# A change to a kernel

A Trainium2 kernel in Tile for eight cores. Each change is traced through the code before it is run; then its result is given, and at the end why.

## The inputs

From the reference program:

~~~python
kernel_name = 'mk_seq_postln_d1_jaxref_r4_28171b'
~~~

The reference program's inputs, by name, type and shape, before any split over the cores:

~~~text
L0_attn_x: bfloat16 [8, 512, 512]
L0_attn_W: bfloat16 [512, 512]
L0_attn_target_W: bfloat16 [512, 512]
L0_attn_delta_W: bfloat16 [512, 512]
L0_ffn_W_syn: bfloat16 [2048, 512]
L0_ffn_b_syn: bfloat16 [2048]
L0_ffn_W_out: bfloat16 [512, 2048]
L0_ffn_b_out: bfloat16 [512]
L0_ffn_gamma: bfloat16 [512]
L0_ffn_beta: bfloat16 [512]
~~~

## The kernel

This version passes the check below. Parts that the changes do not touch are left out, as marked.

~~~python
from concourse import mybir
import concourse.bass as bass
from concourse.masks import make_identity
ALU = mybir.AluOpType
AF = mybir.ActivationFunctionType
AX = mybir.AxisListType
ET = mybir.EngineType
f16 = mybir.dt.float16
bf16 = mybir.dt.bfloat16
f32 = mybir.dt.float32
i32 = mybir.dt.int32
i16 = mybir.dt.int16
ALL = [list(range(8))]
NSYN = 2048
CENTER = 199.5
LT_INIT = -(NSYN - CENTER)
EPS = 1e-5
ZQ = 1.2965
SLOPE = 1.0 / 352.6
SPAN = 64.0
def input_shard_spec():
    r = ("core_a", "core_b", "hbm")
    return {
        "L0_attn_x": (r, None, None),
        "L0_attn_W": (r, None),
        "L0_attn_delta_W": (r, None),
        "L0_ffn_W_syn": (r, None),
        "L0_ffn_W_out": (None, r),
    }
class Plan:
    LAT = 0.13
    def __init__(self):
        self.ops = []
        self.writer = {}
        self.readers = {}
    def add(self, eng, dur, fn, r=(), w=(), pri=0.0, after=0.0):
        i = len(self.ops)
        deps = set()
        for k in r:
            if k in self.writer:
                deps.add(self.writer[k])
            self.readers.setdefault(k, []).append(i)
        for k in w:
            if k in self.writer:
                deps.add(self.writer[k])
            deps.update(self.readers.get(k, ()))
            self.writer[k] = i
            self.readers[k] = []
        deps.discard(i)
        self.ops.append(dict(eng=eng, dur=dur, fn=fn, deps=deps, pri=pri, after=after))
    def order(self):
        n = len(self.ops)
        done, start, need = [None] * n, [None] * n, [0] * n
# ... lines 54 to 61 left out
        free, seq = {}, []
# ... lines 63 to 84 left out
    def emit(self, fill):
        seq = self.order()
        last = 0.0
        for i in seq:
            o = self.ops[i]
            if o["eng"] == PEE:
                fill(last, self.start[i], i)
                last = self.start[i] + o["dur"]
            if o["fn"] is not None:
                o["fn"]()
DVE, ACT, POOL, PEE, SP = "DVE", "ACT", "POOL", "PE", "SP"
MM = 0.263
TR = 0.066
CFG = {'priA': [-27.9, -25.28, -2.83, -2.79], 'priC': [-4.59, -6.29, -0.34, -2.03, -4.52, -2.32, -4.65, -3.67], 'priZ': [-6.39, -5.01, -5.05, -0.55, 0.11, -2.88, -3.77, -0.08], 'pri': [-0.63, -0.83, 0.92, 4.59], 'cnt': ['DADDD', 'AADAD', 'ADAAD', 'AADAD'], 'y': ['POOL', 'DVE', 'POOL', 'POOL'], 'hid': [('DVE', 'POOL'), ('POOL', 'DVE'), ('DVE', 'DVE'), ('DVE', 'DVE')], 'ev': [('ACT', 'ACT'), ('ACT', 'ACT'), ('ACT', 'ACT'), ('ACT', 'ACT')], 'ln': ['ACT', 'ACT', 'DVE', 'DVE'], 'fix': 1.4}
def kernel(tc, ins, outs):
    nc = tc.nc
    V, S, G, PE = nc.vector, nc.scalar, nc.gpsimd, nc.tensor
    x, W, dW = ins["L0_attn_x"], ins["L0_attn_W"], ins["L0_attn_delta_W"]
    Wsyn, Wout = ins["L0_ffn_W_syn"], ins["L0_ffn_W_out"]
    bsyn, bout = ins["L0_ffn_b_syn"], ins["L0_ffn_b_out"]
    gamma, beta = ins["L0_ffn_gamma"], ins["L0_ffn_beta"]
    out = outs[0]
    P = Plan()
    add = P.add
    with (
        tc.tile_pool(name="cst", bufs=1) as cst,
        tc.tile_pool(name="ps", bufs=1, space=bass.MemoryType.PSUM) as psp,
    ):
        def sb(name, shape, dt):
            return cst.tile(shape, dt, name=name)
        totS = sb("totS", [128, 8, 2], f32)
        totO = sb("totO", [128, 8, 2], f32)
        ST = sb("ST", [128, 8, 4, 64], f16)
        WS = [sb(f"WS{j}", [128, 8, 4, 128], f16) for j in range(2)]
        WO = sb("WO", [128, 8, 2, 512], f16)
        og = [sb(f"og{t}", [128, 8, 512], bf16) for t in range(4)]
        fl4 = lambda a: a[:].rearrange("p r a b -> p r (a b)")
        shared = [totS[:], totO[:], fl4(ST), fl4(WS[0]), fl4(WS[1]), fl4(WO)] + [o[:] for o in og]
        sname = ["totS", "totO", "ST", "WS0", "WS1", "WO", "og0", "og1", "og2", "og3"]
        pzb = [psp.tile([128, 2, 512], f32, name=f"pz{i}") for i in range(2)]
        ptb = [psp.tile([128, 1024], f16, name=f"pt{i}") for i in range(2)]
        pob = [psp.tile([128, 512], f32, name=f"po{i}") for i in range(2)]
        with (
            tc.manual_schedule(engines={ET.PE, ET.Activation, ET.DVE, ET.Pool}),
            tc.collective(replica_groups=ALL, shared_outs=shared, sems=10) as cc,
        ):
            sems = list(cc.sems)
            def gather(i, src, skey, us, pri):
                def f():
                    inc = cc.remote_dma_broadcast_einops(shared[i], src, remote_sem=sems[i], repeat="R p f -> S p R f")
                    cc.wait_inc(sems[i], inc, acquire=[shared[i]])
                add(POOL, 0.06, f, r=[skey], w=["trig" + sname[i]], pri=pri, after=0.4)
                add("DMA", us, None, r=["trig" + sname[i]], w=[sname[i]], pri=pri, after=1.3)
            def load(name, shape, dt, src, us, pri, view=None, r=()):
                t = sb(name, shape, dt) if shape else None
                dst = t[:] if view is None else (view(t) if shape else view)
                add(ACT, 0.06, lambda: nc.scalar.dma_start(out=dst, in_=src), r=r, w=["ld" + name], pri=pri, after=1.1)
                add("DMA", us, None, r=["ld" + name], w=[name], pri=pri, after=0.9)
                return t
            wa = load("wa", [64, 512], bf16, W[:, :], 0.2, -80)
            wd = load("wd", [64, 512], bf16, dW[:, :], 0.2, -79)
            ws = load("ws", [128, 2, 512], bf16, Wsyn[:, :].rearrange("(j p) d -> p j d", p=128), 0.8, -78)
            xs = sb("xs", [128, 4, 512], bf16)
            xv = x[0, :, :].rearrange("(t p) i -> p t i", p=128)
            load("xs0", None, None, xv[:, 0:2, :], 0.8, -77, xs[:, 0:2, :])
            bsr = load("bsr", [1, 8, 2, 128], bf16, bsyn[:].unsqueeze(0), 0.02, -76, lambda t: t[:].rearrange("o r j p -> o (r j p)"))
            def late_loads():
                load("xs1", None, None, xv[:, 2:4, :], 0.8, -29.5, xs[:, 2:4, :], r=["partSb"])
                wo = load("wo", [128, 4, 256], bf16, Wout[:, :].rearrange("(k p) n -> p k n", p=128), 0.8, -29.4, r=["partSb"])
                bsq = load("bsq", [128, 16], bf16, bsyn[:].rearrange("(p f) -> p f", p=128), 0.06, -29.3, r=["partSb"])
                return wo, bsq
            def last_loads():
                bor = load("bor", [1, 512], bf16, bout[:].unsqueeze(0), 0.02, -2, r=["sq0"])
                gam = load("gam", [128, 512], bf16, gamma[:].unsqueeze(0).broadcast_to([128, 512]), 0.4, -2, r=["sq0"])
                bet = load("bet", [128, 512], bf16, beta[:].unsqueeze(0).broadcast_to([128, 512]), 0.4, -2, r=["sq0"])
                return bor, gam, bet
            idh = sb("idh", [128, 128], f16)
            idb = sb("idb", [128, 128], bf16)
            ones1 = sb("ones1", [1, 128], bf16)
# ... lines 164 to 170 left out
            kk2 = sb("kk2", [128, 3], f32)
            add(ACT, 1.3, lambda: S.preload_act_table_set("sqrt_and_others"), pri=-50)
            add(POOL, 1.6, lambda: make_identity(nc, idh[:]), w=["idh"], pri=-50)
            def consts():
                V.memset(onesf[:], 1.0)
                V.memset(epst[:], EPS)
                V.memset(cbias[:], LT_INIT / 128)
                V.memset(fcst[:, 0:1], 16384.0)
                V.memset(fcst[:, 1:2], 8192.0)
                V.memset(fcst[:, 2:3], 1641.0)
                V.memset(ones1[:], 1.0)
                V.memset(kk2[:, 1:2], -SPAN)
                for k in range(8):
                    V.memset(iot[:, k:k + 1], k - 3.5)
            add(DVE, 0.9, consts, w=["fcst", "cbias", "ones1", "onesf", "epst", "iot", "kk2c"], pri=-50)
            add(DVE, 0.11, lambda: V.tensor_copy(idb[:], idh[:]), r=["idh"], w=["idb"], pri=-40)
            junk = sb("junk", [128, 2048], f16)
            partS = sb("partS", [128, 2], f32)
            partO = sb("partO", [128, 2], f32)
            add(DVE, 0.6, lambda: V.tensor_reduce(partS[:, 0:1], ws[:, 0, :], AX.X, ALU.add, apply_absolute_value=True), r=["ws"], w=["partSa"], pri=-30)
            add(ACT, 0.62, lambda: S.activation(junk[:, 0:512], ws[:, 1, :], AF.Abs, accum_out=partS[:, 1:2]), r=["ws"], w=["partSb"], pri=-30)
            add(POOL, 0.0, None, r=["partSa", "partSb"], w=["partS"], pri=-30)
            gather(0, partS[:], "partS", 0.03, -30)
            wo, bsq = late_loads()
            wsT = psp_bf(pzb[0], bf16)
            def tr_ws():
                for j in range(2):
                    for k in range(4):
                        PE.transpose(wsT[:, (j * 4 + k) * 128:(j * 4 + k + 1) * 128], ws[:, j, k * 128:(k + 1) * 128], idb[:])
            add(PEE, 0.85, tr_ws, r=["ws", "idb"], w=["pz0"], pri=-29)
            wsum = sb("wsum", [64, 512], f16)
            add(DVE, 0.34, lambda: V.tensor_tensor(wsum[:], wa[:], wd[:], ALU.add), r=["wa", "wd"], w=["wsum"], pri=-29)
            stl = sb("stl", [128, 256], f16)
            def tr_w():
                for k in range(4):
                    PE.transpose(ptb[0][:, k * 64:(k + 1) * 64], wsum[:, k * 128:(k + 1) * 128], idh[0:64, 0:64])
            add(PEE, 0.4, tr_w, r=["wsum", "idh"], w=["pt0"], pri=-28)
            add(ACT, 0.3, lambda: S.copy(stl[:], ptb[0][:, 0:256]), r=["pt0"], w=["stl"], pri=-28)
            gather(2, stl[:], "stl", 1.46, -28)
            xT = sb("xT", [128, 4, 4, 128], bf16)
            for h in range(2):
                pk = f"pt{1 - h}"
                pb = psp_bf(ptb[1 - h], bf16)
                def tr_x(h=h, pb=pb):
                    for tt in range(2):
                        for k in range(4):
                            PE.transpose(pb[:, (tt * 4 + k) * 128:(tt * 4 + k + 1) * 128], xs[:, 2 * h + tt, k * 128:(k + 1) * 128], idb[:])
                add(PEE, 0.6, tr_x, r=[f"xs{h}", "idb"], w=[pk], pri=[-27.5, -20][h])
                add(DVE, 0.6, lambda h=h, pb=pb: V.tensor_copy(xT[:, 2 * h:2 * h + 2, :, :].rearrange("p t k n -> p (t k n)"), pb[:, :]), r=[pk], w=[f"xT{h}"], pri=[-27.5, -20][h])
            def scales(tot, tkey, nm, pri):
                ps = pzb[1][:, 1, 0:16] if nm == "S" else ptb[1][:].bitcast(f32)[:, 0:16]
                pkey = "pz1S" if nm == "S" else "pt1"
                add(PEE, 0.14, lambda: PE.matmul(ps, lhsT=onesf[:], rhs=tot[:].rearrange("p r f -> p (r f)"), start=True, stop=True), r=[tkey, "onesf"], w=[pkey], pri=pri)
                sm, th, nth, sc = (sb(a + nm, [128, 1], f32) for a in ("sm", "th", "nth", "sc"))
                add(DVE, 0.08, lambda: V.tensor_reduce(sm[:], ps, AX.X, ALU.add), r=[pkey], w=["sm" + nm], pri=pri)
                inv = 1.0 / (NSYN * 512)
                def f():
                    V.tensor_scalar(th[:], sm[:], 0.5 * inv, 0.5e-8, ALU.mult, ALU.add)
                    V.tensor_scalar(nth[:], sm[:], -0.5 * inv, -0.5e-8, ALU.mult, ALU.add)
                    V.tensor_scalar(sc[:], sm[:], inv, None, ALU.mult)
                add(DVE, 0.21, f, r=["sm" + nm], w=["sc" + nm], pri=pri)
                return th, nth, sc
            def quantise(src, skey, n, nm, sk, sck, pri):
                th, nth, sc = sk
                neg, pos, q = (sb(a + nm, [128, n], f16) for a in ("neg", "pos", "q"))
                d = 0.45 if n == 512 else 0.72
                add(DVE, d, lambda: V.tensor_scalar(neg[:], src, nth[:], sc[:], ALU.is_lt, ALU.mult), r=[skey, sck], w=["neg" + nm], pri=pri)
                add(DVE, d, lambda: V.tensor_scalar(pos[:], src, th[:], sc[:], ALU.is_gt, ALU.mult), r=[skey, sck], w=["pos" + nm], pri=pri)
                add(DVE, d * 0.8, lambda: V.tensor_tensor(q[:], pos[:], neg[:], ALU.subtract), r=["neg" + nm, "pos" + nm], w=["q" + nm], pri=pri)
                return q
            scS = scales(totS, "totS", "S", -26)
            qs = []
            for j in range(2):
                q = quantise(wsT[:, j * 512:(j + 1) * 512], "pz0", 512, f"s{j}", scS, "scS", [-26, -24.5][j])
                qs.append(q)
                gather(3 + j, q[:], f"qs{j}", 2.92, -26)
            sqa = sb("sqa", [128, 3], f32)
            add(ACT, 0.62, lambda: S.activation(junk[:, 0:512], qs[0][:], AF.Square, scale=1.0 / 16.0, accum_out=sqa[:, 0:1]), r=["qs0"], w=["sq0"], pri=-5)
            add(ACT, 0.62, lambda: S.activation(junk[:, 0:512], qs[1][:], AF.Square, scale=1.0 / 16.0, accum_out=sqa[:, 1:2]), r=["qs1"], w=["sq1"], pri=-5)
            add(ACT, 0.3, lambda: S.activation(junk[:, 0:16], bsq[:], AF.Square, scale=1.0 / (NSYN ** 0.5), accum_out=sqa[:, 2:3]), r=["bsq"], w=["sq2"], pri=-5)
            add(PEE, 0.1, lambda: PE.matmul(pzb[1][:, 1, 32:35], lhsT=onesf[:], rhs=sqa[:], start=True, stop=True), r=["sq0", "sq1", "sq2", "onesf"], w=["pz1V"], pri=-5)
            var0, sig, k1 = (sb(a, [128, 1], f32) for a in ("var0", "sig", "k1"))
            add(DVE, 0.08, lambda: V.tensor_reduce(var0[:], pzb[1][:, 1, 32:35], AX.X, ALU.add), r=["pz1V"], w=["var0"], pri=-5)
            add(ACT, 0.1, lambda: S.activation(sig[:], var0[:], AF.Sqrt), r=["var0"], w=["sig"], pri=-5)
            def kconst():
                V.tensor_scalar(k1[:], sig[:], ZQ, None, ALU.mult)
                V.tensor_scalar(kk2[:, 0:1], sig[:], -SPAN * SLOPE, None, ALU.mult)
                V.tensor_scalar(kk2[:, 2:3], sig[:], -SLOPE, None, ALU.mult)
# ... lines 259 to 263 left out
            fjunk = sb("fjunk", [128, NSYN], f16)
            def small(shape=(128, 1), dt=f32):
                uid[0] += 1
                return sb(f"sm_{uid[0]}", list(shape), dt), f"sm_{uid[0]}"
            def ln_stats(src, skey, pri):
                st, kst = small((128, 6))
                mv, kmv = small((128, 2))
                rs, krs = small()
                add(DVE, 0.6, lambda: V.bn_stats(st[:], src), r=[skey], w=[kst], pri=pri)
                add(DVE, 0.075, lambda: V.bn_aggr(mv[:], st[:]), r=[kst], w=[kmv], pri=pri - 0.01)
                sd, ksd = small()
                add(ACT, 0.19, lambda: S.activation(sd[:], mv[:, 1:2], AF.Sqrt, bias=epst[:]), r=[kmv, "epst"], w=[ksd], pri=pri - 0.01)
                add(DVE, 0.075, lambda: V.reciprocal(rs[:], sd[:]), r=[ksd], w=[krs], pri=pri - 0.01)
                return mv, kmv, rs, krs
            def neg_mean(mv, kmv, rs, krs, pri):
                nm, knm = small()
                add(DVE, 0.13, lambda: V.tensor_scalar(nm[:], mv[:, 0:1], rs[:], -1.0, ALU.mult, ALU.mult), r=[kmv, krs], w=[knm], pri=pri - 0.01)
                return nm, knm
# ... lines 282 to 285 left out
            for t in range(4):
                pri = CFG["priA"][t]
                y, yk = pob[t == 1], f"po{int(t == 1)}"
                def mmA(t=t, y=y):
                    for k in range(4):
                        PE.matmul(y[:], lhsT=xT[:, t, k, :], rhs=ST[:, :, k, :], start=(k == 0), stop=False)
                        PE.matmul(y[:, k * 128:(k + 1) * 128], lhsT=xT[:, t, k, :], rhs=idb[:], start=False, stop=(k == 3))
                add(PEE, 4 * MM + 4 * TR, mmA, r=[f"xT{t // 2}", "ST", "idb"], w=[yk], pri=pri)
                phase[len(P.ops) - 1] = 1
                mv, kmv, rs, krs = ln_stats(y[:], yk, pri)
                nm, knm = neg_mean(mv, kmv, rs, krs, pri)
                add(ACT, 0.66, lambda t=t, y=y, rs=rs, nm=nm: S.activation(x1[t][:], y[:], AF.Identity, scale=rs[:], bias=nm[:]), r=[yk, krs, knm], w=[f"x1_{t}"], pri=pri)
                pk = f"pt{t % 2}"
                def tr1(t=t):
                    for k in range(4):
                        PE.transpose(ptb[t % 2][:, k * 128:(k + 1) * 128], x1[t][:, k * 128:(k + 1) * 128], idh[:])
                add(PEE, 0.28, tr1, r=[f"x1_{t}", "idh"], w=[pk], pri=pri)
                add(DVE, 0.33, lambda t=t: V.tensor_copy(x1T[t][:].rearrange("p k n -> p (k n)"), ptb[t % 2][:, 0:512]), r=[pk], w=[f"x1T_{t}"], pri=pri)
                add(POOL, 1.1, lambda t=t: G.tensor_tensor(xb[t][:], x1[t][:], bet[:], ALU.add), r=[f"x1_{t}", "bet"], w=[f"xb_{t}"], pri=5 + t)
            add(DVE, 0.6, lambda: V.tensor_reduce(partO[:, 0:1], wo[:, 0:2, :], AX.XY, ALU.add, apply_absolute_value=True), r=["wo", "x1T_1"], w=["partOa"], pri=-2.2)
            add(ACT, 0.62, lambda: S.activation(junk[:, 0:512], wo[:, 2:4, :].rearrange("p k n -> p (k n)"), AF.Abs, accum_out=partO[:, 1:2]), r=["wo", "x1T_1"], w=["partOb"], pri=-2.2)
            add(POOL, 0.0, None, r=["partOa", "partOb"], w=["partO"], pri=-2.2)
            gather(1, partO[:], "partO", 0.03, -2.2)
            woT = psp_bf(pob[1], bf16)
            def tr_wo():
                for k in range(4):
                    for j in range(2):
                        PE.transpose(woT[:, j * 512 + k * 128:j * 512 + (k + 1) * 128], wo[:, k, j * 128:(j + 1) * 128], idb[:])
            add(PEE, 0.85, tr_wo, r=["wo", "idb"], w=["po1"], pri=-2.2)
            scO = scales(totO, "totO", "O", -2)
            q = quantise(woT[:, :], "po1", 1024, "o", scO, "scO", -2)
            gather(5, q[:], "qo", 5.83, -2)
            grp = lambda ap: ap.rearrange("p (g f) -> p g f", f=2)
            zb = [sb(f"z{t}", [128, NSYN], f16) for t in range(4)]
            mb = [sb(f"m{t}", [128, NSYN], f16) for t in range(4)]
            hTb = [sb(f"hT{i}", [128, 16, 128], f16) for i in range(2)]
            zs_all = []
            for t in range(4):
                zs, kzs = small((128, 2))
                zs_all.append((zs, kzs))
            order = [(0, 0), (0, 1), (1, 0), (1, 1), (2, 0), (2, 1), (3, 0), (3, 1)]
            for n, (t, j) in enumerate(order):
                i = n % 2
                pk = [f"pz{i}a", f"pz{i}b"] + ([] if n > 1 else ["pz0"] if n == 0 else ["pz1S", "pz1V"])
                pb = pzb[i]
                def mmB(t=t, j=j, pb=pb):
                    for b in range(2):
                        PE.matmul(pb[:, b, :], lhsT=ones1[:], rhs=bsr[:, 4 * b:4 * b + 4, j, :], start=True, stop=False)
                def mmC(t=t, j=j, pb=pb):
                    for k in range(4):
                        for b in range(2):
                            PE.matmul(pb[:, b, :], lhsT=x1T[t][:, k, :], rhs=WS[j][:, 4 * b:4 * b + 4, k, :], start=False, stop=(k == 3))
                pri = CFG["priC"][n]
                add(PEE, 2 * MM, mmB, r=["bsr", "ones1"], w=pk, pri=pri)
                phase[len(P.ops) - 1] = 1
                add(PEE, 8 * MM, mmC, r=[f"x1T_{t}", f"WS{j}"], w=pk, pri=pri)
                phase[len(P.ops) - 1] = 1
                zs, kzs = zs_all[t]
                add(ACT, 1.0, lambda t=t, j=j, pb=pb, zs=zs: S.activation(zb[t][:, j * 1024:(j + 1) * 1024], pb[:].rearrange("p b n -> p (b n)"), AF.Copy, accum_out=zs[:, j:j + 1]), r=pk, w=[f"z{t}_{j}", kzs + str(j)], pri=CFG["priZ"][n])
            for t in range(4):
                pri = CFG["pri"][t]
                z, msk = zb[t], mb[t]
                zr = [f"z{t}_0", f"z{t}_1"]
                mk = f"m{t}"
# ... lines 350 to 353 left out
                add(DVE, 0.13, lambda st=st, zm=zm: V.tensor_scalar(st[:, 2:3], zm[:], 1.0 / NSYN, k1[:], ALU.mult, ALU.add), r=[kzm, "k1"], w=[kst + "t"], pri=pri - 0.5)
                def count(s, ks, how, pri=pri, z=z, msk=msk, zr=zr, mk=mk):
                    if how == "A":
                        raw, kraw = small()
                        add(ACT, 2.0, lambda: S.activation(junk[:], z[:], AF.Sign, scale=-1.0, bias=s[:, 2:3], accum_out=raw[:]), r=zr + [ks + "t"], w=[kraw], pri=pri)
                        add(DVE, 0.07, lambda: V.tensor_scalar(s[:, 3:4], raw[:], 0.5, LT_INIT + NSYN / 2, ALU.mult, ALU.add), r=[kraw], w=[ks + "e"], pri=pri - 0.5)
                    elif how == "P":
                        add(DVE, 0.66, lambda: V.tensor_scalar(msk[:], z[:], s[:, 2:3], None, ALU.is_lt), r=zr + [ks + "t"], w=[mk], pri=pri)
                        def fold():
                            for c in range(16):
                                PE.matmul(pob[1][:, 0:128], lhsT=idh[:], rhs=msk[:, c * 128:(c + 1) * 128], start=(c == 0), stop=(c == 15))
                        add(PEE, 16 * TR, fold, r=[mk, "idh"], w=["po1"], pri=pri)
                        add(ACT, 0.32, lambda: S.activation(junk[:, 0:128], pob[1][:, 0:128], AF.Identity, bias=cbias[:], accum_out=s[:, 3:4]), r=["po1", "cbias"], w=[ks + "e"], pri=pri)
                    else:
                        add(DVE, 1.2, lambda: V.tensor_scalar(msk[:], z[:], s[:, 2:3], LT_INIT, ALU.is_lt, ALU.add, accum_out=s[:, 3:4]), r=zr + [ks + "t"], w=[ks + "e", mk], pri=pri)
                count(st, kst, CFG["cnt"][t][0])
                for it in range(4):
                    ns, kns = small((128, 6))
                    if it == 0:
                        add(DVE, 0.13, lambda ns=ns, st=st: V.scalar_tensor_tensor(ns[:, 2:3], st[:, 3:4], kk2[:, 2:3], st[:, 2:3], ALU.mult, ALU.add), r=[kst + "t", kst + "e", "k1"], w=[kns + "t"], pri=pri - 0.5)
                        def bracket(st=st):
                            V.tensor_tensor(st[:, 0:2], st[:, 2:4], kk2[:, 0:2], ALU.add)
                            V.tensor_tensor(st[:, 4:6], st[:, 2:4], kk2[:, 0:2], ALU.subtract)
                        add(DVE, 0.14, bracket, r=[kst + "t", kst + "e", "k1"], w=[kst + "b"], pri=pri - 0.2)
                    up, kup = small((128, 1), i32)
                    spri = pri - 0.5 if it > 0 else pri - 0.2
                    add(DVE, 0.07, lambda up=up, st=st: V.tensor_scalar(up[:], st[:, 3:4], 0.0, None, ALU.is_lt), r=[kst + "e"], w=[kup], pri=spri)
                    dst = grp(ns[:])[:, 0:3:2, :]
                    add(DVE, 0.07, lambda dst=dst, st=st: V.tensor_copy(dst, grp(st[:, 0:4])), r=[kst + "t", kst + "e", kst + "b"], w=[kns + "b"], pri=spri + 0.01)
                    add(DVE, 0.075, lambda dst=dst, st=st, up=up: V.copy_predicated(dst, up[:].unsqueeze(2).broadcast_to([128, 2, 2]), grp(st[:, 2:6])), r=[kst + "t", kst + "e", kst + "b", kup], w=[kns + "b"], pri=spri)
                    if it > 0:
                        df, kdf = small((128, 2))
                        rc, krc = small()
                        u, ku = small()
                        add(DVE, 0.07, lambda df=df, ns=ns: V.tensor_tensor(df[:], ns[:, 0:2], ns[:, 4:6], ALU.subtract), r=[kns + "b"], w=[kdf], pri=spri)
                        add(DVE, 0.075, lambda rc=rc, df=df: V.reciprocal(rc[:], df[:, 1:2]), r=[kdf], w=[krc], pri=spri)
                        add(DVE, 0.13, lambda u=u, df=df, rc=rc, ns=ns: V.scalar_tensor_tensor(u[:], df[:, 0:1], rc[:], ns[:, 1:2], ALU.mult, ALU.mult), r=[kdf, krc, kns + "b"], w=[ku], pri=spri)
                        add(DVE, 0.07, lambda ns=ns, u=u: V.tensor_tensor(ns[:, 2:3], ns[:, 0:1], u[:], ALU.subtract), r=[kns + "b", ku], w=[kns + "t"], pri=spri)
                    if it == 3:
                        e2, ke2 = small((128, 2))
                        inw, kin = small((128, 2), i32)
                        ev = grp(ns[:])[:, 0:3:2, 1]
                        add(DVE, 0.07, lambda e2=e2, ev=ev: V.tensor_tensor(e2[:], ev, ev, ALU.mult), r=[kns + "b"], w=[ke2], pri=spri + 0.01)
                        add(DVE, 0.07, lambda e2=e2, inw=inw: V.tensor_scalar(inw[:], e2[:], 16.0, None, ALU.is_le), r=[ke2], w=[kin], pri=spri + 0.01)
                        add(DVE, 0.075, lambda ns=ns, inw=inw: V.copy_predicated(ns[:, 2:3], inw[:, 0:1], ns[:, 0:1]), r=[kin, kns + "b"], w=[kns + "t"], pri=spri)
                        add(DVE, 0.075, lambda ns=ns, inw=inw: V.copy_predicated(ns[:, 2:3], inw[:, 1:2], ns[:, 4:5]), r=[kin, kns + "b"], w=[kns + "t"], pri=spri)
                    st, kst = ns, kns
                    count(st, kst, CFG["cnt"][t][it + 1])
                cand, kcand = small((128, 8))
                T, kT = small()
                cj, kcj = small((128, 8))
                okr, kok = small()
                flg, kflg = small((1, 1), i32)
# ... lines 407 to 409 left out
                add(DVE, 0.07, lambda flg=flg: V.tensor_scalar(flg[:], pob[1][0:1, 0:1], 127.5, None, ALU.is_lt), r=["po1"], w=[kflg], pri=pri - 0.4)
                R, kR = small()
                add(DVE, 0.07, lambda R=R: V.memset(R[:], 0.0), w=[kR], pri=-4)
                def repair(z=z, R=R, flg=flg, t=t):
                    used = [z, R, flg, fcur, fstp, fthr, fraw, fsgn, fbit, fjunk, fcst]
                    fsem = tc.alloc_semaphore(f"fix{t}")
# ... lines 416 to 447 left out
                for h in range(2):
                    eng = he[h]
                    hs = slice(h * 1024, (h + 1) * 1024)
                    add(eng, 0.57 if eng == DVE else 2.0, lambda z=z, msk=msk, eng=eng, hs=hs: (V if eng == DVE else G).tensor_tensor(msk[:, hs], z[:, hs], msk[:, hs], ALU.mult), r=zr + [mk], w=[mk + str(h)], pri=pri - 0.3)
                    def trh(h=h, msk=msk):
                        for c in range(8):
                            PE.transpose(ptb[h][:, c * 128:(c + 1) * 128], msk[:, (h * 8 + c) * 128:(h * 8 + c + 1) * 128], idh[:])
                    add(PEE, 8 * TR, trh, r=[mk + str(h), "idh"], w=[f"pt{h}"], pri=pri - 0.5)
                    ee = CFG["ev"][t][h]
                    add(ee, 0.9 if ee == ACT else 0.6, lambda h=h, hT=hT, ee=ee: (S.copy if ee == ACT else V.tensor_copy)(hT[:, h * 8:(h + 1) * 8, :].rearrange("p c n -> p (c n)"), ptb[h][:]), r=[f"pt{h}"], w=[kh + str(h)], pri=pri - 0.5)
                def mmD0(o=o, t=t):
                    PE.matmul(o, lhsT=ones1[:], rhs=bor[:], start=True, stop=False)
                    for k in range(4):
                        PE.matmul(o[:, k * 128:(k + 1) * 128], lhsT=x1T[t][:, k, :], rhs=idh[:], start=False, stop=False)
                def mmD(h, o=o, hT=hT, t=t):
                    for c in range(8 * h, 8 * h + 8):
                        PE.matmul(o, lhsT=hT[:, c, :], rhs=WO[:, c % 8, c // 8, :], start=False, stop=(c == 15))
                add(PEE, MM + 4 * TR, mmD0, r=["bor", f"x1T_{t}", "idh", "ones1"], w=[ok], pri=pri - 0.6)
                add(PEE, 8 * MM, lambda mmD=mmD: mmD(0), r=[kh + "0", "WO"], w=[ok], pri=pri - 0.5)
                add(PEE, 8 * MM, lambda mmD=mmD: mmD(1), r=[kh + "1", "WO"], w=[ok], pri=pri - 0.5)
                lp = pri - 0.4
                mv, kmv, rs, krs = ln_stats(o, ok, lp)
                g2, kg = sb(f"g2_{t}", [128, 512], f16), f"g2_{t}"
                r2, kr = sb(f"r2_{t}", [128, 512], f16), f"r2_{t}"
                if CFG["ln"][t] == DVE:
                    add(DVE, 0.7, lambda g2=g2, o=o, mv=mv: V.scalar_tensor_tensor(g2[:], o, mv[:, 0:1], gam[:], ALU.subtract, ALU.mult), r=[ok, kmv, "gam"], w=[kg], pri=lp)
                    add(DVE, 0.66, lambda r2=r2, g2=g2, rs=rs, t=t: V.scalar_tensor_tensor(r2[:], g2[:], rs[:], xb[t][:], ALU.mult, ALU.add), r=[kg, krs, f"xb_{t}"], w=[kr], pri=lp)
                else:
                    nm, knm = neg_mean(mv, kmv, rs, krs, lp)
                    w2, kw = sb(f"w2_{t}", [128, 512], f16), f"w2_{t}"
                    add(ACT, 0.66, lambda w2=w2, o=o, rs=rs, nm=nm: S.activation(w2[:], o, AF.Identity, scale=rs[:], bias=nm[:]), r=[ok, krs, knm], w=[kw], pri=lp)
                    add(POOL, 1.1, lambda g2=g2, w2=w2: G.tensor_tensor(g2[:], w2[:], gam[:], ALU.mult), r=[kw, "gam"], w=[kg], pri=pri - 0.5)
                    add(POOL, 1.1, lambda r2=r2, g2=g2, t=t: G.tensor_tensor(r2[:], g2[:], xb[t][:], ALU.add), r=[kg, f"xb_{t}"], w=[kr], pri=pri - 0.5)
                mv, kmv, rs, krs = ln_stats(r2[:], kr, lp)
                ob = sb(f"ob{t}", [128, 512], bf16)
                add(DVE, 0.32, lambda ob=ob, r2=r2, mv=mv, rs=rs: V.tensor_scalar(ob[:], r2[:], mv[:, 0:1], rs[:], ALU.subtract, ALU.mult), r=[kr, kmv, krs], w=[f"ob{t}"], pri=lp)
                gather(6 + t, ob[:], f"ob{t}", 2.92, pri - 0.6)
                add(SP, 0.06, lambda t=t: nc.sync.dma_start(out=out[:, t * 128:(t + 1) * 128, :].rearrange("r p d -> p r d"), in_=og[t][:]), r=[f"og{t}"], w=[f"st{t}"], pri=pri, after=0.9)
                add("DMA", 3.15, None, r=[f"st{t}"], w=[f"out{t}"], pri=pri, after=0.9)
            seen = [0]
            def fill(a, b, i):
                seen[0] += i in phase
                if 0 < seen[0] < len(phase):
                    return
                early = seen[0] == 0
                d = 0.213 if early and a < 6 else 0.14
                n = int((0.85 if early else 0.6) * (b - a) / d) if b - a > 0.4 else 0
                dst = pzb[0][:, 1, 0:256] if early else pob[0][:, 0:256]
                for _ in range(min(n, 200)):
                    PE.matmul(dst, lhsT=dz[:, 0:128], rhs=dz[:, 0:256], start=True, stop=True)
            P.emit(fill)
def psp_bf(tile, dt):
    ap = tile[:]
    if len(ap.shape) == 3:
        ap = ap.rearrange("p a b -> p (a b)")
    return ap.bitcast(dt)[:, 0:1024]
~~~

## The check

Each version is built for the chip and then run in the instruction-level simulator with its race detector on. The run must end, and the outputs must be finite and agree with the reference within bounds. A version can fail by a data race, a semaphore race, a deadlock, NaN or inf, wrong values, a read of memory that it has not written, or a refusal by the build. The simulator fills memory that was never written with NaN and refuses most reads of bytes that still belong to an earlier tile. Tile gives a tile its slot at its first write; tiles of one tag take their slots in the order in which the code first writes them, while other ready work may be reordered; a deadlock over slots is found when the kernel is built. The race detector takes semaphore waits and drains, with what follows from them, as order. Queue order serves between TensorE's matmuls and transposes, except in the row-tile case below; on another engine it does not order a compute instruction's write after an earlier compute instruction's read, whatever the distance. It also counts as data races, when nothing orders them, two engines on one PSUM bank and 32-partition quadrant, reads included; two matmuls from different row tiles of one tiling mode into one bank and quadrant; and two Pool instructions in which different Q7 cores both read or both write the same 16 partitions, the cores being counted from each operand's start partition. A wait on an engine's compute instruction covers its earlier compute instructions. Most reads of SBUF or PSUM bytes last written under another tensor's name are refused, padding included.

## Change 1, to the kernel above

~~~diff
--- before.py
+++ after.py
@@ -17,7 +17,8 @@
 EPS = 1e-5
 ZQ = 1.2965
 SLOPE = 1.0 / 352.6
-SPAN = 64.0
+SPAN = 32.0
+DZ = 480
 def input_shard_spec():
     r = ("core_a", "core_b", "hbm")
     return {
@@ -26,6 +27,7 @@
         "L0_attn_delta_W": (r, None),
         "L0_ffn_W_syn": (r, None),
         "L0_ffn_W_out": (None, r),
+        "L0_ffn_b_syn": (r,),
     }
 class Plan:
     LAT = 0.13
@@ -115,18 +117,18 @@
         totS = sb("totS", [128, 8, 2], f32)
         totO = sb("totO", [128, 8, 2], f32)
         ST = sb("ST", [128, 8, 4, 64], f16)
-        WS = [sb(f"WS{j}", [128, 8, 4, 128], f16) for j in range(2)]
+        WS = [sb(f"WS{j}", [128, 8, 4, 64], f16) for j in range(4)]
         WO = sb("WO", [128, 8, 2, 512], f16)
         og = [sb(f"og{t}", [128, 8, 512], bf16) for t in range(4)]
         fl4 = lambda a: a[:].rearrange("p r a b -> p r (a b)")
-        shared = [totS[:], totO[:], fl4(ST), fl4(WS[0]), fl4(WS[1]), fl4(WO)] + [o[:] for o in og]
-        sname = ["totS", "totO", "ST", "WS0", "WS1", "WO", "og0", "og1", "og2", "og3"]
+        shared = [totS[:], totO[:], fl4(ST), fl4(WO)] + [fl4(w) for w in WS] + [o[:] for o in og]
+        sname = ["totS", "totO", "ST", "WO", "WS0", "WS1", "WS2", "WS3", "og0", "og1", "og2", "og3"]
         pzb = [psp.tile([128, 2, 512], f32, name=f"pz{i}") for i in range(2)]
         ptb = [psp.tile([128, 1024], f16, name=f"pt{i}") for i in range(2)]
         pob = [psp.tile([128, 512], f32, name=f"po{i}") for i in range(2)]
         with (
             tc.manual_schedule(engines={ET.PE, ET.Activation, ET.DVE, ET.Pool}),
-            tc.collective(replica_groups=ALL, shared_outs=shared, sems=10) as cc,
+            tc.collective(replica_groups=ALL, shared_outs=shared, sems=12) as cc,
         ):
             sems = list(cc.sems)
             def gather(i, src, skey, us, pri):
@@ -147,12 +149,11 @@
             xs = sb("xs", [128, 4, 512], bf16)
             xv = x[0, :, :].rearrange("(t p) i -> p t i", p=128)
             load("xs0", None, None, xv[:, 0:2, :], 0.8, -77, xs[:, 0:2, :])
-            bsr = load("bsr", [1, 8, 2, 128], bf16, bsyn[:].unsqueeze(0), 0.02, -76, lambda t: t[:].rearrange("o r j p -> o (r j p)"))
+            bcol = load("bcol", [128, 2], bf16, bsyn[:].rearrange("(j p) -> p j", p=128), 0.1, -76)
             def late_loads():
                 load("xs1", None, None, xv[:, 2:4, :], 0.8, -29.5, xs[:, 2:4, :], r=["partSb"])
                 wo = load("wo", [128, 4, 256], bf16, Wout[:, :].rearrange("(k p) n -> p k n", p=128), 0.8, -29.4, r=["partSb"])
-                bsq = load("bsq", [128, 16], bf16, bsyn[:].rearrange("(p f) -> p f", p=128), 0.06, -29.3, r=["partSb"])
-                return wo, bsq
+                return wo
             def last_loads():
                 bor = load("bor", [1, 512], bf16, bout[:].unsqueeze(0), 0.02, -2, r=["sq0"])
                 gam = load("gam", [128, 512], bf16, gamma[:].unsqueeze(0).broadcast_to([128, 512]), 0.4, -2, r=["sq0"])
@@ -191,13 +192,7 @@
             add(ACT, 0.62, lambda: S.activation(junk[:, 0:512], ws[:, 1, :], AF.Abs, accum_out=partS[:, 1:2]), r=["ws"], w=["partSb"], pri=-30)
             add(POOL, 0.0, None, r=["partSa", "partSb"], w=["partS"], pri=-30)
             gather(0, partS[:], "partS", 0.03, -30)
-            wo, bsq = late_loads()
-            wsT = psp_bf(pzb[0], bf16)
-            def tr_ws():
-                for j in range(2):
-                    for k in range(4):
-                        PE.transpose(wsT[:, (j * 4 + k) * 128:(j * 4 + k + 1) * 128], ws[:, j, k * 128:(k + 1) * 128], idb[:])
-            add(PEE, 0.85, tr_ws, r=["ws", "idb"], w=["pz0"], pri=-29)
+            wo = late_loads()
             wsum = sb("wsum", [64, 512], f16)
             add(DVE, 0.34, lambda: V.tensor_tensor(wsum[:], wa[:], wd[:], ALU.add), r=["wa", "wd"], w=["wsum"], pri=-29)
             stl = sb("stl", [128, 256], f16)
@@ -218,8 +213,8 @@
                 add(PEE, 0.6, tr_x, r=[f"xs{h}", "idb"], w=[pk], pri=[-27.5, -20][h])
                 add(DVE, 0.6, lambda h=h, pb=pb: V.tensor_copy(xT[:, 2 * h:2 * h + 2, :, :].rearrange("p t k n -> p (t k n)"), pb[:, :]), r=[pk], w=[f"xT{h}"], pri=[-27.5, -20][h])
             def scales(tot, tkey, nm, pri):
-                ps = pzb[1][:, 1, 0:16] if nm == "S" else ptb[1][:].bitcast(f32)[:, 0:16]
-                pkey = "pz1S" if nm == "S" else "pt1"
+                ps = pzb[1][:, 1, 0:16] if nm == "S" else pob[0][:, 0:16]
+                pkey = "pz1S" if nm == "S" else "po0"
                 add(PEE, 0.14, lambda: PE.matmul(ps, lhsT=onesf[:], rhs=tot[:].rearrange("p r f -> p (r f)"), start=True, stop=True), r=[tkey, "onesf"], w=[pkey], pri=pri)
                 sm, th, nth, sc = (sb(a + nm, [128, 1], f32) for a in ("sm", "th", "nth", "sc"))
                 add(DVE, 0.08, lambda: V.tensor_reduce(sm[:], ps, AX.X, ALU.add), r=[pkey], w=["sm" + nm], pri=pri)
@@ -239,15 +234,30 @@
                 add(DVE, d * 0.8, lambda: V.tensor_tensor(q[:], pos[:], neg[:], ALU.subtract), r=["neg" + nm, "pos" + nm], w=["q" + nm], pri=pri)
                 return q
             scS = scales(totS, "totS", "S", -26)
-            qs = []
+            th, nth, sc = scS
+            qs, sqa = [], sb("sqa", [128, 3], f32)
+            qps = pzb[0][:, 0, :].bitcast(f16).rearrange("p (j k n) -> p j k n", j=2, k=4)
             for j in range(2):
-                q = quantise(wsT[:, j * 512:(j + 1) * 512], "pz0", 512, f"s{j}", scS, "scS", [-26, -24.5][j])
+                neg, pos, q, qz = (sb(f"{a}{j}", [128, 512], f16) for a in ("neg", "pos", "q", "qz"))
+                q0 = sb(f"q0{j}", [128, 1], f32)
+                qT = sb(f"qT{j}", [128, 2, 4, 64], f16)
                 qs.append(q)
-                gather(3 + j, q[:], f"qs{j}", 2.92, -26)
-            sqa = sb("sqa", [128, 3], f32)
-            add(ACT, 0.62, lambda: S.activation(junk[:, 0:512], qs[0][:], AF.Square, scale=1.0 / 16.0, accum_out=sqa[:, 0:1]), r=["qs0"], w=["sq0"], pri=-5)
-            add(ACT, 0.62, lambda: S.activation(junk[:, 0:512], qs[1][:], AF.Square, scale=1.0 / 16.0, accum_out=sqa[:, 1:2]), r=["qs1"], w=["sq1"], pri=-5)
-            add(ACT, 0.3, lambda: S.activation(junk[:, 0:16], bsq[:], AF.Square, scale=1.0 / (NSYN ** 0.5), accum_out=sqa[:, 2:3]), r=["bsq"], w=["sq2"], pri=-5)
+                pri = [-26, -24.5][j]
+                add(DVE, 0.28, lambda neg=neg, j=j: V.tensor_scalar(neg[:], ws[:, j, :], nth[:], sc[:], ALU.is_lt, ALU.mult), r=["ws", "scS"], w=[f"neg{j}"], pri=pri)
+                add(DVE, 0.28, lambda pos=pos, j=j: V.tensor_scalar(pos[:], ws[:, j, :], th[:], sc[:], ALU.is_gt, ALU.mult), r=["ws", "scS"], w=[f"pos{j}"], pri=pri)
+                add(DVE, 0.29, lambda neg=neg, pos=pos, q=q: V.tensor_tensor(q[:], pos[:], neg[:], ALU.subtract), r=[f"neg{j}", f"pos{j}"], w=[f"q{j}"], pri=pri)
+                add(DVE, 0.07, lambda q=q, q0=q0: V.tensor_copy(q0[:], q[:, DZ:DZ + 1]), r=[f"q{j}"], w=[f"q0{j}"], pri=pri)
+                add(DVE, 0.2, lambda q=q, q0=q0, qz=qz: V.tensor_scalar(qz[:], q[:], q0[:], None, ALU.subtract), r=[f"q{j}", f"q0{j}"], w=[f"qz{j}"], pri=pri)
+                add(DVE, 0.07, lambda qz=qz, j=j: V.tensor_copy(qz[:, DZ:DZ + 1], bcol[:, j:j + 1]), r=["bcol"], w=[f"qz{j}"], pri=pri)
+                def tr_q(qz=qz, j=j):
+                    for k in range(4):
+                        PE.transpose(qps[:, j, k, :], qz[:, k * 128:(k + 1) * 128], idh[:])
+                add(PEE, 0.3, tr_q, r=[f"qz{j}", "idh"], w=[f"pz0q{j}"], pri=pri)
+                add(DVE, 0.33, lambda qT=qT, j=j: V.tensor_copy(qT[:], qps[:, j, :, :].rearrange("p k (h c) -> p h k c", h=2)), r=[f"pz0q{j}"], w=[f"qT{j}"], pri=pri)
+                for h in range(2):
+                    gather(4 + 2 * j + h, qT[:, h, :, :].rearrange("p k c -> p (k c)"), f"qT{j}", 1.46, pri)
+                add(ACT, 0.62, lambda q=q, j=j: S.activation(junk[:, 0:512], q[:], AF.Square, scale=1.0 / 16.0, accum_out=sqa[:, j:j + 1]), r=[f"q{j}"], w=[f"sq{j}"], pri=-5)
+            add(ACT, 0.3, lambda: S.activation(junk[:, 0:2], bcol[:], AF.Square, scale=1.0 / 16.0, accum_out=sqa[:, 2:3]), r=["bcol"], w=["sq2"], pri=-5)
             add(PEE, 0.1, lambda: PE.matmul(pzb[1][:, 1, 32:35], lhsT=onesf[:], rhs=sqa[:], start=True, stop=True), r=["sq0", "sq1", "sq2", "onesf"], w=["pz1V"], pri=-5)
             var0, sig, k1 = (sb(a, [128, 1], f32) for a in ("var0", "sig", "k1"))
             add(DVE, 0.08, lambda: V.tensor_reduce(var0[:], pzb[1][:, 1, 32:35], AX.X, ALU.add), r=["pz1V"], w=["var0"], pri=-5)
@@ -289,8 +299,8 @@
                 def mmA(t=t, y=y):
                     for k in range(4):
                         PE.matmul(y[:], lhsT=xT[:, t, k, :], rhs=ST[:, :, k, :], start=(k == 0), stop=False)
-                        PE.matmul(y[:, k * 128:(k + 1) * 128], lhsT=xT[:, t, k, :], rhs=idb[:], start=False, stop=(k == 3))
-                add(PEE, 4 * MM + 4 * TR, mmA, r=[f"xT{t // 2}", "ST", "idb"], w=[yk], pri=pri)
+                    PE.matmul(y[:], lhsT=idb[:], rhs=xs[:, t, :], start=False, stop=True)
+                add(PEE, 4 * MM + 4 * TR, mmA, r=[f"xT{t // 2}", f"xs{t // 2}", "ST", "idb"], w=[yk], pri=pri)
                 phase[len(P.ops) - 1] = 1
                 mv, kmv, rs, krs = ln_stats(y[:], yk, pri)
                 nm, knm = neg_mean(mv, kmv, rs, krs, pri)
@@ -301,20 +311,21 @@
                         PE.transpose(ptb[t % 2][:, k * 128:(k + 1) * 128], x1[t][:, k * 128:(k + 1) * 128], idh[:])
                 add(PEE, 0.28, tr1, r=[f"x1_{t}", "idh"], w=[pk], pri=pri)
                 add(DVE, 0.33, lambda t=t: V.tensor_copy(x1T[t][:].rearrange("p k n -> p (k n)"), ptb[t % 2][:, 0:512]), r=[pk], w=[f"x1T_{t}"], pri=pri)
+                add(DVE, 0.06, lambda t=t: V.memset(x1T[t][DZ % 128:DZ % 128 + 1, DZ // 128, :], 1.0), w=[f"x1T_{t}"], pri=pri)
                 add(POOL, 1.1, lambda t=t: G.tensor_tensor(xb[t][:], x1[t][:], bet[:], ALU.add), r=[f"x1_{t}", "bet"], w=[f"xb_{t}"], pri=5 + t)
             add(DVE, 0.6, lambda: V.tensor_reduce(partO[:, 0:1], wo[:, 0:2, :], AX.XY, ALU.add, apply_absolute_value=True), r=["wo", "x1T_1"], w=["partOa"], pri=-2.2)
             add(ACT, 0.62, lambda: S.activation(junk[:, 0:512], wo[:, 2:4, :].rearrange("p k n -> p (k n)"), AF.Abs, accum_out=partO[:, 1:2]), r=["wo", "x1T_1"], w=["partOb"], pri=-2.2)
             add(POOL, 0.0, None, r=["partOa", "partOb"], w=["partO"], pri=-2.2)
             gather(1, partO[:], "partO", 0.03, -2.2)
-            woT = psp_bf(pob[1], bf16)
+            woT = psp_bf(ptb[1], bf16)
             def tr_wo():
                 for k in range(4):
                     for j in range(2):
                         PE.transpose(woT[:, j * 512 + k * 128:j * 512 + (k + 1) * 128], wo[:, k, j * 128:(j + 1) * 128], idb[:])
-            add(PEE, 0.85, tr_wo, r=["wo", "idb"], w=["po1"], pri=-2.2)
+            add(PEE, 0.85, tr_wo, r=["wo", "idb"], w=["pt1"], pri=-2.2)
             scO = scales(totO, "totO", "O", -2)
-            q = quantise(woT[:, :], "po1", 1024, "o", scO, "scO", -2)
-            gather(5, q[:], "qo", 5.83, -2)
+            q = quantise(woT[:, :], "pt1", 1024, "o", scO, "scO", -2)
+            gather(3, q[:], "qo", 5.83, -2)
             grp = lambda ap: ap.rearrange("p (g f) -> p g f", f=2)
             zb = [sb(f"z{t}", [128, NSYN], f16) for t in range(4)]
             mb = [sb(f"m{t}", [128, NSYN], f16) for t in range(4)]
@@ -324,24 +335,21 @@
                 zs, kzs = small((128, 2))
                 zs_all.append((zs, kzs))
             order = [(0, 0), (0, 1), (1, 0), (1, 1), (2, 0), (2, 1), (3, 0), (3, 1)]
-            for n, (t, j) in enumerate(order):
+            for n, (t, jp) in enumerate(order):
                 i = n % 2
-                pk = [f"pz{i}a", f"pz{i}b"] + ([] if n > 1 else ["pz0"] if n == 0 else ["pz1S", "pz1V"])
                 pb = pzb[i]
-                def mmB(t=t, j=j, pb=pb):
-                    for b in range(2):
-                        PE.matmul(pb[:, b, :], lhsT=ones1[:], rhs=bsr[:, 4 * b:4 * b + 4, j, :], start=True, stop=False)
-                def mmC(t=t, j=j, pb=pb):
-                    for k in range(4):
-                        for b in range(2):
-                            PE.matmul(pb[:, b, :], lhsT=x1T[t][:, k, :], rhs=WS[j][:, 4 * b:4 * b + 4, k, :], start=False, stop=(k == 3))
                 pri = CFG["priC"][n]
-                add(PEE, 2 * MM, mmB, r=["bsr", "ones1"], w=pk, pri=pri)
-                phase[len(P.ops) - 1] = 1
-                add(PEE, 8 * MM, mmC, r=[f"x1T_{t}", f"WS{j}"], w=pk, pri=pri)
-                phase[len(P.ops) - 1] = 1
                 zs, kzs = zs_all[t]
-                add(ACT, 1.0, lambda t=t, j=j, pb=pb, zs=zs: S.activation(zb[t][:, j * 1024:(j + 1) * 1024], pb[:].rearrange("p b n -> p (b n)"), AF.Copy, accum_out=zs[:, j:j + 1]), r=pk, w=[f"z{t}_{j}", kzs + str(j)], pri=CFG["priZ"][n])
+                pks = [f"pz{i}a", f"pz{i}b"]
+                for b in range(2):
+                    j = 2 * jp + b
+                    def mmC(t=t, j=j, b=b, pb=pb):
+                        for k in range(4):
+                            PE.matmul(pb[:, b, :], lhsT=x1T[t][:, k, :], rhs=WS[j][:, :, k, :], start=(k == 0), stop=(k == 3))
+                    early = ([] if n > 1 else ["pz0q0", "pz0q1"] if n == 0 else ["pz1S", "pz1V"])
+                    add(PEE, 4 * MM, mmC, r=[f"x1T_{t}", f"WS{j}"], w=[pks[b]] + early, pri=pri)
+                    phase[len(P.ops) - 1] = 1
+                add(ACT, 1.0, lambda t=t, jp=jp, pb=pb, zs=zs: S.activation(zb[t][:, jp * 1024:(jp + 1) * 1024], pb[:].rearrange("p b n -> p (b n)"), AF.Copy, accum_out=zs[:, jp:jp + 1]), r=pks, w=[f"z{t}_{jp}", kzs + str(jp)], pri=CFG["priZ"][n])
             for t in range(4):
                 pri = CFG["pri"][t]
                 z, msk = zb[t], mb[t]
@@ -369,19 +377,26 @@
                 count(st, kst, CFG["cnt"][t][0])
                 for it in range(4):
                     ns, kns = small((128, 6))
+                    if it < 2:
+                        add(DVE, 0.13, lambda ns=ns, st=st: V.scalar_tensor_tensor(ns[:, 2:3], st[:, 3:4], kk2[:, 2:3], st[:, 2:3], ALU.mult, ALU.add), r=[kst + "t", kst + "e", "k1"], w=[kns + "t"], pri=pri - 0.5)
                     if it == 0:
-                        add(DVE, 0.13, lambda ns=ns, st=st: V.scalar_tensor_tensor(ns[:, 2:3], st[:, 3:4], kk2[:, 2:3], st[:, 2:3], ALU.mult, ALU.add), r=[kst + "t", kst + "e", "k1"], w=[kns + "t"], pri=pri - 0.5)
+                        st, kst = ns, kns
+                        count(st, kst, CFG["cnt"][t][1])
+                        continue
+                    spri = pri - 0.2
+                    if it == 1:
                         def bracket(st=st):
                             V.tensor_tensor(st[:, 0:2], st[:, 2:4], kk2[:, 0:2], ALU.add)
                             V.tensor_tensor(st[:, 4:6], st[:, 2:4], kk2[:, 0:2], ALU.subtract)
-                        add(DVE, 0.14, bracket, r=[kst + "t", kst + "e", "k1"], w=[kst + "b"], pri=pri - 0.2)
+                        add(DVE, 0.14, bracket, r=[kst + "t", kst + "e", "k1"], w=[kst + "b"], pri=spri)
+                    else:
+                        spri = pri - 0.5
                     up, kup = small((128, 1), i32)
-                    spri = pri - 0.5 if it > 0 else pri - 0.2
                     add(DVE, 0.07, lambda up=up, st=st: V.tensor_scalar(up[:], st[:, 3:4], 0.0, None, ALU.is_lt), r=[kst + "e"], w=[kup], pri=spri)
                     dst = grp(ns[:])[:, 0:3:2, :]
                     add(DVE, 0.07, lambda dst=dst, st=st: V.tensor_copy(dst, grp(st[:, 0:4])), r=[kst + "t", kst + "e", kst + "b"], w=[kns + "b"], pri=spri + 0.01)
                     add(DVE, 0.075, lambda dst=dst, st=st, up=up: V.copy_predicated(dst, up[:].unsqueeze(2).broadcast_to([128, 2, 2]), grp(st[:, 2:6])), r=[kst + "t", kst + "e", kst + "b", kup], w=[kns + "b"], pri=spri)
-                    if it > 0:
+                    if it > 1:
                         df, kdf = small((128, 2))
                         rc, krc = small()
                         u, ku = small()
@@ -390,13 +405,11 @@
                         add(DVE, 0.13, lambda u=u, df=df, rc=rc, ns=ns: V.scalar_tensor_tensor(u[:], df[:, 0:1], rc[:], ns[:, 1:2], ALU.mult, ALU.mult), r=[kdf, krc, kns + "b"], w=[ku], pri=spri)
                         add(DVE, 0.07, lambda ns=ns, u=u: V.tensor_tensor(ns[:, 2:3], ns[:, 0:1], u[:], ALU.subtract), r=[kns + "b", ku], w=[kns + "t"], pri=spri)
                     if it == 3:
-                        e2, ke2 = small((128, 2))
-                        inw, kin = small((128, 2), i32)
-                        ev = grp(ns[:])[:, 0:3:2, 1]
-                        add(DVE, 0.07, lambda e2=e2, ev=ev: V.tensor_tensor(e2[:], ev, ev, ALU.mult), r=[kns + "b"], w=[ke2], pri=spri + 0.01)
+                        e2, ke2 = small()
+                        inw, kin = small((128, 1), i32)
+                        add(DVE, 0.07, lambda e2=e2, st=st: V.tensor_tensor(e2[:], st[:, 3:4], st[:, 3:4], ALU.mult), r=[kst + "e"], w=[ke2], pri=spri + 0.01)
                         add(DVE, 0.07, lambda e2=e2, inw=inw: V.tensor_scalar(inw[:], e2[:], 16.0, None, ALU.is_le), r=[ke2], w=[kin], pri=spri + 0.01)
-                        add(DVE, 0.075, lambda ns=ns, inw=inw: V.copy_predicated(ns[:, 2:3], inw[:, 0:1], ns[:, 0:1]), r=[kin, kns + "b"], w=[kns + "t"], pri=spri)
-                        add(DVE, 0.075, lambda ns=ns, inw=inw: V.copy_predicated(ns[:, 2:3], inw[:, 1:2], ns[:, 4:5]), r=[kin, kns + "b"], w=[kns + "t"], pri=spri)
+                        add(DVE, 0.075, lambda ns=ns, inw=inw, st=st: V.copy_predicated(ns[:, 2:3], inw[:], st[:, 2:3]), r=[kin, kst + "t"], w=[kns + "t"], pri=spri)
                     st, kst = ns, kns
                     count(st, kst, CFG["cnt"][t][it + 1])
                 cand, kcand = small((128, 8))
@@ -451,18 +464,17 @@
                     add(eng, 0.57 if eng == DVE else 2.0, lambda z=z, msk=msk, eng=eng, hs=hs: (V if eng == DVE else G).tensor_tensor(msk[:, hs], z[:, hs], msk[:, hs], ALU.mult), r=zr + [mk], w=[mk + str(h)], pri=pri - 0.3)
                     def trh(h=h, msk=msk):
                         for c in range(8):
-                            PE.transpose(ptb[h][:, c * 128:(c + 1) * 128], msk[:, (h * 8 + c) * 128:(h * 8 + c + 1) * 128], idh[:])
+                            PE.transpose(ptb[h][:, c * 128:(c + 1) * 128], msk[:].rearrange("p (j r c) -> p j r c", j=4, r=8)[:, 2 * h:2 * h + 2, c, :], idh[:])
                     add(PEE, 8 * TR, trh, r=[mk + str(h), "idh"], w=[f"pt{h}"], pri=pri - 0.5)
                     ee = CFG["ev"][t][h]
                     add(ee, 0.9 if ee == ACT else 0.6, lambda h=h, hT=hT, ee=ee: (S.copy if ee == ACT else V.tensor_copy)(hT[:, h * 8:(h + 1) * 8, :].rearrange("p c n -> p (c n)"), ptb[h][:]), r=[f"pt{h}"], w=[kh + str(h)], pri=pri - 0.5)
                 def mmD0(o=o, t=t):
                     PE.matmul(o, lhsT=ones1[:], rhs=bor[:], start=True, stop=False)
-                    for k in range(4):
-                        PE.matmul(o[:, k * 128:(k + 1) * 128], lhsT=x1T[t][:, k, :], rhs=idh[:], start=False, stop=False)
+                    PE.matmul(o, lhsT=idh[:], rhs=x1[t][:], start=False, stop=False)
                 def mmD(h, o=o, hT=hT, t=t):
                     for c in range(8 * h, 8 * h + 8):
                         PE.matmul(o, lhsT=hT[:, c, :], rhs=WO[:, c % 8, c // 8, :], start=False, stop=(c == 15))
-                add(PEE, MM + 4 * TR, mmD0, r=["bor", f"x1T_{t}", "idh", "ones1"], w=[ok], pri=pri - 0.6)
+                add(PEE, 2 * MM, mmD0, r=["bor", f"x1_{t}", "idh", "ones1"], w=[ok], pri=pri - 0.6)
                 add(PEE, 8 * MM, lambda mmD=mmD: mmD(0), r=[kh + "0", "WO"], w=[ok], pri=pri - 0.5)
                 add(PEE, 8 * MM, lambda mmD=mmD: mmD(1), r=[kh + "1", "WO"], w=[ok], pri=pri - 0.5)
                 lp = pri - 0.4
@@ -481,7 +493,7 @@
                 mv, kmv, rs, krs = ln_stats(r2[:], kr, lp)
                 ob = sb(f"ob{t}", [128, 512], bf16)
                 add(DVE, 0.32, lambda ob=ob, r2=r2, mv=mv, rs=rs: V.tensor_scalar(ob[:], r2[:], mv[:, 0:1], rs[:], ALU.subtract, ALU.mult), r=[kr, kmv, krs], w=[f"ob{t}"], pri=lp)
-                gather(6 + t, ob[:], f"ob{t}", 2.92, pri - 0.6)
+                gather(8 + t, ob[:], f"ob{t}", 2.92, pri - 0.6)
                 add(SP, 0.06, lambda t=t: nc.sync.dma_start(out=out[:, t * 128:(t + 1) * 128, :].rearrange("r p d -> p r d"), in_=og[t][:]), r=[f"og{t}"], w=[f"st{t}"], pri=pri, after=0.9)
                 add("DMA", 3.15, None, r=[f"st{t}"], w=[f"out{t}"], pri=pri, after=0.9)
             seen = [0]
~~~

### Trace

**Step 1. The hunks, in order.**
- `SPAN` goes from 64 to 32; `DZ = 480` is new.
- `L0_ffn_b_syn` is sharded, so each core holds 256 biases.
- `WS` becomes four tiles [128, 8, 4, 64]; `shared` is reordered; sems go from 10 to 12.
- `bsr` and `bsq` are removed and `bcol` [128, 2] is new; `tr_ws` is removed.
- `scales` "O" moves from `ptb[1]` to `pob[0]`.
- W_syn is quantised before the transpose: `q`, `q0`, `qz`, `qps` (`pzb[0]`, bank 0), `qT`, two gathers per j.
- `mmA` adds the residual by one matmul `idb` x `xs`.
- A memset sets one row of `x1T` to 1.0.
- `woT` moves from `pob[1]` to `ptb[1]`; its gather is now index 3.
- `mmB` is removed; `mmC` runs once per bank.
- The threshold search gets two slope steps, then the bracket.
- `trh` reads a strided mask; `mmD0` uses `x1`; the output gathers start at 8.

**Step 2. Do the gather indices still match?** `shared` is totS 0, totO 1, ST 2, WO 3, WS0..3 at 4..7, og0..3 at 8..11. The calls use 0, 2, `4 + 2 * j + h` (4, 5, 6, 7), 1, 3 and `8 + t` (8..11). There are twelve semaphores, each used once. Sizes: `qT[:, h, :, :]` gives 4*64 = 256 per partition, and `fl4(WS)` has 4*64 = 256; `qo` has 1024 against 2*512. Every count matches.

**Step 3. Is the bias trick algebraically right?** `qz` is q minus its column 480, per neuron. Summed against x1 this subtracts q0 times the sum of x1 over the features. x1 comes from `scale=rs, bias=nm` with no gamma or beta, so that sum is zero apart from f16 rounding. Column 480 of `qz` is then zero and is replaced by `bcol`. After the transpose it sits at k = 480 // 128 = 3, partition 480 % 128 = 96. The memset writes `x1T[t][96:97, 3, :]`, the same place. The term becomes 1.0 * bias.

The rounding residue is roughly 512 errors of about 1e-4, adding at random to a few thousandths of sc. z is about 17 sc and is itself stored in f16 with a step of that order. The loss is comparable with what the f16 store already costs.

**Step 4. Who else reads `x1T` after the memset?** The earlier `mmD0` took its residual from `x1T`, which would now hold a 1.0 row. The new line is `PE.matmul(o, lhsT=idh[:], rhs=x1[t][:], ...)`, and its key is `x1_{t}`. `mmC` reads `x1T_{t}`, whose last writer is the memset; the copy precedes it by the write key and Tile adds the wait. Partition 96 is a quadrant start. `xb` reads `x1`. Nothing reads the altered row as data.

**Step 5. Does `bcol` match the rows?** `ws` is "(j p) d -> p j d" and `bcol` is "(j p) -> p j" over the local 256, so neuron j*128+p agrees. Its source has a last step of 128 elements, which the Trainium skill's DMA page describes as one descriptor per element: slow, 256 descriptors, yet legal. Variance: `scale=1/16` squares to 1/256, the mean over the local 256 like the q terms. It only sets a starting guess.

**Step 6. PSUM in the new quantiser.** `qps` is `pzb[0][:, 0, :]` as f16: 2*4*128 = 1024 elements, 2 KiB, one bank. `tr_q` for j=1 writes this bank while the copy for j=0 may read it. The Plan keys differ (`pz0q0`, `pz0q1`), so only Tile orders them; its bank tracker serialises two engines on one bank within a tensor. A transpose clears written-bits but not data, and nothing accumulates there. `fill` early writes bank 1 of `pz0`, which is separate. Transpose dtypes are all f16. The copy to `qT` has three free dimensions on each side.

**Step 7. Late binding.** The lambdas run in `emit`. `neg`, `pos`, `q`, `q0`, `qz`, `qT`, `j` are default arguments. `nth`, `th`, `sc` are not, but the printed lines assign them at kernel level only once; the other assignments are locals of `scales` and `quantise`. Tile names `q00`, `q01` differ from `q0`, `q1`, and so do the Plan keys.

**Step 8. `mmC` and the z layout.** For n=0, jp=0: j=0 goes to bank 0 with `WS[0][:, :, k, :]` = 8*64 = 512 columns, start at k=0, stop at k=3; j=1 goes to bank 1. n=3 is (1, 1): `pzb[1]`, WS2 and WS3. n=7 is the same for t=3. Each bank holds one group, so no start clears another group. Keys: n=0 waits on `pz0q0` and `pz0q1`, n=1 on `pz1S` and `pz1V`, later trips on the ACT reader. `phase` still counts two per n.

z is (jj, r, c) with neuron jj*64+c of core r. `trh` takes `[:, 2 * h:2 * h + 2, c, :]`, that is neurons h*128..h*128+127 of core c, in order. hT chunk h*8+c meets `WO[:, c % 8, c // 8, :]`, core c, half h. The permutation agrees. The operand is [128, 2, 64] with step 512 between the halves; its two dimensions lie along the partition. The skill page on SBUF operands allows later dimensions as steps within the partition.

**Step 9. `pob[0]` and `ptb[1]`.** `woT` is 1024 bf16, one bank, keyed `pt1` after `tr1` of t=1 and t=3; `trh` h=1 follows the quantiser reads by key. `scales` "O" in `pob[0]` is keyed `po0`, after `mmA` for t=0, 2, 3. Could a late `fill`, which also writes `pob[0][:, 0:256]`, land between the sum and its reduce? Late fills need `seen` equal to `len(phase)`. The sum has pri -2, ahead of n=2 at -0.34, and totO is triggered after `x1T_1`, so it is likely placed while `mmC` still runs and no fill is emitted. Where it came later, a fill needs a PE gap above 0.4, while the reduce follows the sum at once if DVE is free. `order` is partly left out; a small risk remains.

**Step 10. The search.** it=0: slope step, count with index 1, `continue`. it=1: slope step on `ns[:, 2:3]`, bracket written to `st[:, 0:2]` and `st[:, 4:6]`, all six columns present before `st[:, 2:6]` is read. it=2 and it=3: false position; at it=3 the previous point is kept if its e squared is at most 16. Counts use index it+1 up to 4, always 'D', which writes the mask. A miss goes to `repair`, partly left out, which is triggered by the flag.

**Step 11. `mmA`.** `idb` transposed times `xs[:, t, :]` adds x itself, bf16 with bf16; the read key `xs{t // 2}` was added. The start at k=0 covers the bank.

**Step 12. Weighing.** No printed line yields a fault. The riskiest accesses are the three-dimensional transpose operand, closed by its steps staying within the partition, and the `pob[0]` sum beside `fill`, which is very probably closed by the `seen` test. The element-wise `bcol` load could meet a builder check that the skill does not mention. The forecast is that the version passes.

Verdict before the run: it passes the check (chance of passing: 69 in 100).

### Result

The version was refused by the build.

~~~text
AssertionError: matmul: the stationary operand (lhsT) lowers to [[2048, 128], [512, 2], [1, 64]], which must be a [K, M] pattern with exactly one free dimension (got 3 dims including the partition dim); slice or rearrange lhsT so its free dims merge (the compiler back end: "RHS AP can only have one free dimension")
~~~

## Trying a fix

The message rejects a stationary operand of pattern [[2048, 128], [512, 2], [1, 64]]: one partition dimension and two free ones. It is `msk` in `trh`. The change stores z as (j, r, c) with j=4, r=8 and 64 columns, so `[:, 2 * h:2 * h + 2, c, :]` takes two runs of 64 that lie 8 * 64 = 512 apart and cannot merge. The transpose loads this data as `lhsT`; step 8 checked only that the steps stay within a partition. A repair can give each core's 128 neurons of half h one contiguous run. The ACT evacuation already moves every z element, so it can store (r, b, c) without another pass or tile; the old `trh` slice then fits `WO`. The other printed stationary operands have one free dimension.

~~~diff
--- before.py
+++ after.py
@@ -350,5 +350,5 @@
                     add(PEE, 4 * MM, mmC, r=[f"x1T_{t}", f"WS{j}"], w=[pks[b]] + early, pri=pri)
                     phase[len(P.ops) - 1] = 1
-                add(ACT, 1.0, lambda t=t, jp=jp, pb=pb, zs=zs: S.activation(zb[t][:, jp * 1024:(jp + 1) * 1024], pb[:].rearrange("p b n -> p (b n)"), AF.Copy, accum_out=zs[:, jp:jp + 1]), r=pks, w=[f"z{t}_{jp}", kzs + str(jp)], pri=CFG["priZ"][n])
+                add(ACT, 1.0, lambda t=t, jp=jp, pb=pb, zs=zs: S.activation(zb[t][:, jp * 1024:(jp + 1) * 1024].rearrange("p (r b c) -> p b r c", r=8, b=2), pb[:].rearrange("p b (r c) -> p b r c", r=8), AF.Copy, accum_out=zs[:, jp:jp + 1]), r=pks, w=[f"z{t}_{jp}", kzs + str(jp)], pri=CFG["priZ"][n])
             for t in range(4):
                 pri = CFG["pri"][t]
@@ -465,5 +465,5 @@
                     def trh(h=h, msk=msk):
                         for c in range(8):
-                            PE.transpose(ptb[h][:, c * 128:(c + 1) * 128], msk[:].rearrange("p (j r c) -> p j r c", j=4, r=8)[:, 2 * h:2 * h + 2, c, :], idh[:])
+                            PE.transpose(ptb[h][:, c * 128:(c + 1) * 128], msk[:, (h * 8 + c) * 128:(h * 8 + c + 1) * 128], idh[:])
                     add(PEE, 8 * TR, trh, r=[mk + str(h), "idh"], w=[f"pt{h}"], pri=pri - 0.5)
                     ee = CFG["ev"][t][h]
~~~

Each transpose now reads 128 adjacent columns, and column r*128 + b*64 + c of half h is neuron h*128 + b*64 + c of core r, the row order of `WO`. The printed counts and products do not depend on column order. The activation writes with three free dimensions and sums 1024 values into one column; a shape check on `accum_out` is the new risk. No tile is added. A fault that the build refusal hid, such as in the `pob[0]` sum, remains possible. Chance of passing: 66 in 100.

The patched version passed the check.

The run confirms that the printed stationary operands build and that the (r, b, c) store keeps values within bounds; the patched version was not run on a chip. The patch cures the fault and takes back only the new slice in `trh`: four `WS` tiles and per-bank `mmC` stay. "step 8 checked only that the steps stay within a partition": it also checked the neuron order. The three-free-dimension activation with `accum_out` passed, tested only together with the slice.

## Why change 1 failed

The deciding rule, that lhsT has exactly one free dimension, comes from the message. The Trainium skill's SBUF page describes an operand generally as several step and count pairs; for lhsT the message is narrower. Before the change z was stored per core in runs of 128 neurons, so the slice that `trh` transposed was one contiguous run.

On a chip. The build refuses this version, so no program exists and nothing reaches a chip.

The trace in hindsight. Step 8 went wrong. It reached the exact operand, "[128, 2, 64] with step 512 between the halves", and closed on "The skill page on SBUF operands allows later dimensions as steps within the partition". That rule says which partition an element lies in; it does not say how many free dimensions lhsT may have. The step never asked which matmul operand the mask becomes, and took a general rule for permission.

The diff showed the warning: it removed a slice that was one run and put a rearranged one in its place.

Step 12 named this access among the riskiest and repeated the same false closure; its worry about `bcol` pointed elsewhere, and the patched version keeps that load and passes. Step 10's "always 'D'" is true of index 4, the last count, but not of all the counts: index 1 is 'A' for t=0, 1 and 3. Step 5's "It only sets a starting guess" is too narrow: `kconst` also scales the slope step and the bracket, `kk2[:, 2:3]` and `kk2[:, 0:1]`, by `sig`.

The `fill` risk beside the `pob[0]` sum in step 9 did not decide this result; the patched version keeps those lines, and its run reported nothing there.

To carry over. When a change gives a transpose or matmul a rearranged input, find which operand becomes lhsT, write out its steps and counts, and check that its free dimensions merge into one. A rule about which partitions an operand reaches does not settle that.
